# A change to a kernel

A Trainium2 kernel in raw Bass. Each change is traced through the code before it is run; then its result is given, and at the end why.

## The inputs

The reference program's inputs, by name, type and shape:

~~~text
L0_attn_x: float32 [4, 512, 128]
L0_attn_ln_g: float32 [128]
L0_attn_ln_b: float32 [128]
L0_attn_mh_g: float32 [8, 64]
L0_attn_mh_b: float32 [8, 64]
L0_attn_W_up_l: float32 [256, 128]
L0_attn_b_up_l: float32 [256]
L0_attn_W_up_r: float32 [512, 128]
L0_attn_b_up_r: float32 [512]
L0_attn_W_down: float32 [128, 512]
L0_attn_b_down: float32 [128]
L0_attn_conv_w: float32 [4]
L0_attn_conv_b: float32 []
L0_attn_W_skip: float32 [512, 256]
L0_attn_b_skip: float32 [512]
L0_attn_W_i: float32 [8, 256]
L0_attn_b_i: float32 [8]
L0_attn_W_f: float32 [8, 256]
L0_attn_b_f: float32 [8]
L0_attn_W_o: float32 [512, 256]
L0_attn_b_o: float32 [512]
L0_attn_W_q: float32 [512, 256]
L0_attn_b_q: float32 [512]
L0_attn_W_k: float32 [512, 256]
L0_attn_b_k: float32 [512]
L0_attn_W_v: float32 [512, 256]
L0_attn_b_v: float32 [512]
L0_ffn_w_router: float32 [128, 8]
L0_ffn_w1: float32 [8, 128, 512]
L0_ffn_b1: float32 [8, 512]
L0_ffn_w2: float32 [8, 512, 128]
L0_ffn_b2: float32 [8, 128]
~~~

## The kernel

This version passes the check below. Parts that the changes do not touch are left out, as marked.

~~~python
import math
from contextlib import ExitStack
import concourse.bass as bass
from concourse import mybir
F32 = mybir.dt.float32
F32R = mybir.dt.float32r
BF16 = mybir.dt.bfloat16
I32 = mybir.dt.int32
U32 = mybir.dt.uint32
ALU = mybir.AluOpType
ACT = mybir.ActivationFunctionType
AX_X = mybir.AxisListType.X
P = 128
D = 128
NT = 16
NB = 4
NC = 4
S = NC * P
NE = 8
F = 512
FC = F // P
# ... lines 22 to 27 stand in the diff
HID = H * HD
NP_ = H // 2
EARLY = NT - 4
# ... lines 31 to 34 left out
FROWS = 4
CAP = 15.0
NEG = -1.0e30
CONST = {}
# ... lines 39 to 41 left out
    CONST[_n] = (_at, _w)
    _at += _w
NCONST = _at
FIRST, KEPT = CONST["mask"][0], CONST["sel"][0]
# ... lines 46 to 52 left out
class Steps:
    def __init__(self, eng, sem):
        self.eng, self.sem, self.base, self.n = eng, sem, 0, 0
    def did(self, ins):
        ins.then_inc(self.sem, 1)
        self.n += 1
    def do(self, ins):
        self.did(ins)
        self.eng.wait_ge(self.sem, self.base + self.n)
    def settle(self):
        self.eng.wait_ge(self.sem, self.base + self.n)
    def loop(self, i, per):
        self.before = self.base + self.n
        self.base, self.n, self.per = self.before + i * per, 0, per
    def looped(self, count):
        assert self.n == self.per, (self.n, self.per)
        self.base, self.n = self.before + count * self.per, 0
# ... lines 70 to 80 stand in the diff
        def sem(name):
            return ctx.enter_context(nc.semaphore(name))
        bank = [ctx.enter_context(nc.psum_tensor(f"bank{i}", [P, 512], F32)) for i in range(8)]
        with ExitStack() as first:
            def whole(name, shape):
                return first.enter_context(nc.sbuf_tensor(name, shape, F32))
# ... lines 87 to 90 left out
            WURT = whole("WURT", [P, HID])
            WCT = whole("WCT", [P, 256])
            whole("UNDER_XTL", [P, 512])
# ... lines 94 to 100 stand in the diff
        WQL, WKL, WSKL = (sb(name, [P, 2, HID], F32R) for name in ("WQL", "WKL", "WSKL"))
        WVL, WOL, WURL = (sb(name, [P, HID], F32R) for name in ("WVL", "WOL", "WURL"))
        WCL = sb("WCL", [P, 256], F32R)
        XTL, XCL = sb("XTL", [P, 512], F32R), sb("XCL", [P, 2, 512], F32R)
        X = sb("X", [P, NT, D])
        K = sb("K", [P, KEPT])
# ... lines 107 to 130 left out
        def row(name, w):
# ... lines 132 to 136 left out
        ident = const("ident")
        XN0 = sb("XN0", [P, NT, SLOT])
        XN = [XN0, XN1]
        XNT = sb("XNT", [P, 4, 512])
        ST = sb("ST", [P, NT, 6])
        LNA = sb("LNA", [P, 8, NT])
        EX = sb("EX", [P, NT, NE])
        OH = sb("OH", [P, NT, NE])
        RT = sb("RT", [P, 8, NT])
# ... lines 146 to 153 left out
        FILL1 = sb("FILL1", [P, FROWS, SLOT])
        TRIB, ONESB, OHB = sb("TRIB", [P, P], BF16), sb("ONESB", [P, P], BF16), sb("OHB", [P, 4, NE], BF16)
        CT = sb("CT", [P, 16, NE])
        ROWF = sb("ROWF", [P, 24])
        POS = sb("POS", [P, NT], U32)
# ... lines 159 to 164 stand in the diff
        YB = sb("YB", [P, RING, D])
        QKT = sb("QKT", [P, 8, 512])
        QT, KT = QKT[:, 0:4, :], QKT[:, 4:8, :]
        FILL = QKT[:, :, :].rearrange("p a n -> p (a n)")[:, 0:NBLK * SLOT].rearrange("p (k w) -> p k w", w=SLOT)
        YG = QT.rearrange("p a (t d) -> p (a t) d", d=D)
# ... lines 170 to 200 left out
        RTH = sb("RTH", [P, HID])
        xn_flat = XN0[:, :, :].rearrange("p t w -> p (t w)")
# ... lines 203 to 208 stand in the diff
        w1r_flat = W1R[:, :, :].rearrange("p i n -> p (i n)")
        H2 = w1r_flat[:, 0:HID].rearrange("p (h d) -> p h d", h=H)
        SQ = w1r_flat[:, HID:2 * HID].rearrange("p (h d) -> p h d", h=H)
# ... lines 212 to 214 left out
        OUT = sb("OUT", [P, HID])
        B2R = OUT[:, :].rearrange("p (j d) -> p j d", j=RING)
        OUTT = sb("OUTT", [P, FC, P])
        CREDIT = sb("CREDIT", [1, 13])
        x_loaded = [sem(f"x_loaded_{q}") for q in range(4)]
        first_loaded, consts_loaded, cols_loaded = sem("first_loaded"), sem("consts_loaded"), sem("cols_loaded")
        ffn_loaded, folds_loaded, attn_loaded = sem("ffn_loaded"), sem("folds_loaded"), sem("attn_loaded")
        router_sum, router_ready = sem("router_sum"), sem("router_ready")
# ... lines 223 to 229 stand in the diff
            return [sem(f"{name}_{f}") for f in range(2)]
        def per_ffn_ring(name, n=RING):
            return [[sem(f"{name}_{f}_{i}") for i in range(n)] for f in range(2)]
        var_ready, rstd_ready, xn_ready = per_ffn("var_ready"), per_ffn("rstd_ready"), per_ffn("xn_ready")
        shift_ready = per_ffn("shift_ready")
        xt_full, xt_copied, logits_full = per_ffn("xt_full"), per_ffn("xt_copied"), per_ffn("logits_full")
# ... lines 236 to 247 stand in the diff
        w2_loaded, w_high, w_low = sem("w2_loaded"), sem("w_high"), sem("w_low")
        xt_high, xc_high, xc_low = sem("xt_high"), sem("xc_high"), sem("xc_low")
        a_var, a_rstd, z_ready, first_z_ready = sem("a_var"), sem("a_rstd"), sem("z_ready"), sem("first_z_ready")
        pj_full, pj_free = sem("pj_full"), [sem(f"pj_free_{i}") for i in range(2)]
        tr_full, tr_free = sem("tr_full"), sem("tr_free")
        tanh_ready, xc_ready, rows_ready = sem("tanh_ready"), sem("xc_ready"), sem("rows_ready")
        rth_ready, m3_ready = sem("rth_ready"), sem("m3_ready")
        dm_full, dm_free, st_full, pt_ready = sem("dm_full"), sem("dm_free"), sem("st_full"), sem("pt_ready")
        hv_full, hv_read, cs_ready, qs_ready = sem("hv_full"), sem("hv_read"), sem("cs_ready"), sem("qs_ready")
        cen_ready, sq_ready, hvar_ready = sem("cen_ready"), sem("sq_ready"), sem("hvar_ready")
        hn_ready, outg_ready = sem("hn_ready"), sem("outg_ready")
        PJ = bank[0:2]
        TR, DM = bank[2], bank[3]
# ... lines 261 to 263 left out
        LATE_LOGITS, LATE_RANKS = bank[6], bank[7]
# ... lines 265 to 274 left out
        def pj_full_at(b, use):
            return pj_full, b * NPJ + pj_uses(b).index(use) + 1
        def pj_read_at(b, use):
            return pj_free[pj_bank(use)], b * (NPJ // 2) + pj_uses(b).index(use) // 2 + 2
# ... lines 279 to 286 left out
        def tr_read_at(b, use):
            return tr_free, tr_at(b, use) + 1
# ... lines 289 to 303 left out
        GROUPS = [[(0, NT // 2), (NT // 2, NT)], [(0, NT - 4), (NT - 4, NT)]]
        TAIL = NBLK // RING * RING
        @block.sync
        def _(sp):
            for q in range(4):
                sp.dma_start(X[:, 4 * q:4 * q + 4, :], x_v[:, 4 * q:4 * q + 4, :]).then_inc(x_loaded[q], 16)
            sp.wait_ge(fill_made, 1)
            sp.dma_start(slots[0].rearrange("(p k) w -> p k w", p=P), FILL).then_inc(slots_filled[0], 16)
            sp.dma_start(COLS[:, :], colpack).then_inc(cols_loaded, 16)
            sp.dma_start(BROWS[0:1, :], rowpack[0:NBROW].unsqueeze(0)).then_inc(cols_loaded, 16)
            sp.dma_start(ROWS[:, :], rowpack[NBROW:NBROW + NROW].partition_broadcast(P)).then_inc(cols_loaded, 16)
            sp.dma_start(K[:, FIRST:], consts[:, FIRST:KEPT]).then_inc(consts_loaded, 16)
            sp.dma_start(W1[:, :, :], w1).then_inc(ffn_loaded, 16)
            sp.dma_start(W2[:, :, :, :], w2).then_inc(ffn_loaded, 16)
            sp.dma_start(B2[:, :, :], b2.partition_broadcast(P)).then_inc(ffn_loaded, 16)
            for f in range(2):
# ... lines 320 to 334 stand in the diff
                    sp.wait_ge(xbt_full[f], k + 1)
                    sp.wait_ge(idx_copied[f], k + 1)
                    if f == 1 and j == AHEAD - RING:
                        sp.wait_ge(eid_ready[f], 2)
                        sp.wait_ge(scattered[f], 16 * (NT - EARLY))
                    load_block(k + RING, j, row_of(k + RING))
                if f == 0:
                    sp.wait_ge(scattered[f], 16 * NT)
                else:
                    sp.wait_ge(eid_ready[f], 1)
                first = [row_of(j) for j in range(RING)]
                if f == 1:
                    sp.wait_ge(scattered_early, 16 * EARLY)
                for j in range(RING):
                    load_block(j, j, first[j])
                with sp.Fori(0, TAIL // RING - 1) as n:
                    for j in range(RING):
                        turn(RING * n + j, j, n)
                for k in range(TAIL - RING, NBLK):
# ... lines 354 to 366 stand in the diff
            step = Steps(pool, pool_step)
            step.did(g.memset(MHALF[:, :], -0.5))
            def count(at, pattern, base, per_partition):
# ... lines 370 to 383 left out
            def rstd(f, group):
                lo, hi = GROUPS[f][group]
# ... lines 386 to 389 left out
            def scatter(f, lo, hi, done):
                for t in range(lo, hi):
                    g.indirect_dma_start(out=slots[f], out_offset=bass.IndirectOffsetOnAxis(ap=POS[:, t:t + 1], axis=0),
                                         in_=XN[f][:, t, :], in_offset=None).then_inc(done, 16)
            def ffn(f):
                if f == 0:
                    pool.wait_ge(first_loaded, 32)
                    g.tensor_copy(FILL[:, :, D], const("fill")).then_inc(fill_made, 1)
# ... lines 398 to 402 left out
                    pool.wait_ge(slots_filled[0], 16)
                    pool.wait_ge(pos_ready[0], 1)
                    pool.wait_ge(xn_ready[0], NT)
# ... lines 406 to 419 stand in the diff
                pool.wait_ge(a_var, 2 * b + 2)
# ... lines 421 to 424 left out
            def sequence(b, last):
# ... lines 426 to 434 left out
                    return
# ... lines 436 to 443 stand in the diff
                scatter(1, AMID, EARLY, scattered_early)
# ... lines 445 to 453 left out
        def _(act):
            a = nc.scalar
            act.dma_start(K[:, 0:FIRST], consts[:, 0:FIRST]).then_inc(first_loaded, 16)
# ... lines 457 to 460 left out
            def xn_channels(f, q):
# ... lines 462 to 464 left out
                elif q < 3:
                    act.wait_ge(*pj_full_at(NB - 1, f"xt{q}"))
# ... lines 467 to 470 left out
                a.activation(XNT[:, q, :], bank[q % 2][:, :], ACT.Copy).then_inc(done, 1)
# ... lines 472 to 482 stand in the diff
            def copy_w1(k, e):
# ... lines 484 to 486 left out
                if k >= RING:
                    act.wait_ge(y_ready[1], k - RING + 1)
                a.activation(B2R[:, k % RING, :], B2[:, e, :], ACT.Copy)
                a.activation(W1R[:, k % 2, :], W1[:, e, :], ACT.Copy).then_inc(w1_copied[1], 1)
            experts = []
            def ffn(f):
# ... lines 493 to 497 left out
                if f == 0:
# ... lines 499 to 505 stand in the diff
                    act.wait_ge(consts_loaded, 16)
                    a.activation(IDB[:, :], ident, ACT.Copy)
# ... lines 508 to 515 left out
                    a.activation(WCH[:, :], bank[5][:, 0:256], ACT.Copy).then_inc(w_high, 1)
                    act.wait_ge(fold_full, 4)
                    act.wait_ge(skip_bias_ready, 1)
                    for high, i in ((WURH, 6), (WVH, 7), (WOH, 4)):
                        a.activation(high[:, :], bank[i][:, :], ACT.Copy).then_inc(w_high, 1)
                def x_block(k, j):
                    act.wait_ge(xbt_full[f], k + 1)
# ... lines 523 to 529 stand in the diff
                def turn(k, j, n):
                    if not (isinstance(k, int) and k + 2 >= NBLK):
                        x_block(k + 2, (j + 2) % RING)
                    if not (isinstance(k, int) and k + 1 >= NBLK):
                        relu(k + 1, (j + 1) % RING)
# ... lines 535 to 538 left out
                relu(0, 0)
# ... lines 540 to 547 stand in the diff
            def head_silu(b):
                act.wait_ge(xc_ready, b + 1)
                for j in range(2):
                    act.wait_ge(*pj_full_at(b, f"x{j}"))
# ... lines 552 to 554 left out
                act.wait_ge(*pj_read_at(b, "x0"))
                act.wait_ge(*pj_read_at(b, "x1"))
# ... lines 557 to 560 left out
            def head_gates(b):
                act.wait_ge(*pj_full_at(b, "gates"))
# ... lines 563 to 614 left out
            def chunk(b, c, last):
# ... lines 616 to 637 left out
                if c < NC - 1:
# ... lines 639 to 644 stand in the diff
                if c == 2 and not last:
# ... lines 646 to 692 left out
        def _(pe):
            t_ = nc.tensor
            def mm(o, l, r, start=True, stop=True):
                return t_.matmul(o, l, r, start=start, stop=stop, skip_group_check=True)
# ... lines 697 to 700 left out
            def xn_channels(f, q):
                if f == 0:
                    pe.wait_ge(x_loaded[q], 16)
                else:
                    pe.wait_ge(*tr_read_at(q, "d3"))
                if f == 1 and q == 3:
                    pe.wait_ge(*pj_read_at(NB - 1, "lg"))
                elif f == 1:
                    pj_wait(NB - 1, f"xt{q}")
# ... lines 710 to 716 stand in the diff
            def logits(f, q):
                if f == 0:
                    dst = bank[3]
                    pe.wait_ge(xt_copied[f], q + 1)
                    pe.wait_ge(router_ready, 1)
                else:
                    dst = LATE_LOGITS
                    pe.wait_ge(xt_copied[f], 1)
                    pe.wait_ge(hv_read, NB * NC + 1)
# ... lines 726 to 728 left out
            def early_logits(q):
                pe.wait_ge(*pj_read_at(NB - 1, f"xt{q}"))
# ... lines 731 to 756 left out
            def ffn(f):
# ... lines 758 to 769 left out
                else:
# ... lines 771 to 785 left out
                    for i, w, bias in ((7, WVT, "bv"), (4, WOT, "bo")):
                        for j in range(2):
                            mm(bank[i][:, :], FOLD[:, j, :], w[:, j, :], j == 0, False)
                        mm(bank[i][:, :], ident[0:1, :], row(bias, HID)[0:1, :], False, True).then_inc(fold_full, 1)
# ... lines 790 to 799 left out
                    pe.wait_ge(w2_loaded, 16)
# ... lines 801 to 814 stand in the diff
                    pe.wait_ge(relu_dve[f], k + 1)
                    if not (isinstance(k, int) and k < 2):
                        pe.wait_ge(y_ready[f], k - 1)
# ... lines 818 to 841 left out
            def head_z(b):
                dst = pj_wait(b, "z")
                first = isinstance(b, int) and b == 0
# ... lines 845 to 853 left out
            def head_x(b):
                pe.wait_ge(xt_high, b + 1)
                for j in range(2):
                    at = slice(j * P, (j + 1) * P)
# ... lines 858 to 876 left out
            def head_qk(b, high, low, name, between=None, at_=1):
                if name == "q":
                    pe.wait_ge(xc_high, b + 1)
                for m in range(4):
# ... lines 881 to 883 left out
                    at = slice(m * P, (m + 1) * P)
# ... lines 885 to 909 left out
            def project(b, c, what):
                at = slice(c * P, (c + 1) * P)
# ... lines 912 to 934 left out
            def scores(b, c):
# ... lines 936 to 938 left out
                for m in range(4):
                    for hf in range(2):
                        rows = slice(hf * HD, (hf + 1) * HD)
# ... lines 942 to 945 left out
            def from_state(b, c):
# ... lines 947 to 953 left out
                for m in range(4):
                    for hf in range(2):
                        rows = slice(hf * HD, (hf + 1) * HD)
                        mm(NB_[hf][:, m * 65:(m + 1) * 65], QS[rows, m, :], CS[rows, m, :], m == 0, False)
            def to_state(b, c):
# ... lines 959 to 961 left out
                for h in range(H):
                    rows = slice((h % 2) * HD, (h % 2 + 1) * HD)
# ... lines 964 to 1042 left out
            def sequence(b, last):
                for c in range(NC):
                    chunk(b, c, last)
                if last:
# ... lines 1047 to 1051 left out
                    pe.wait_ge(roots_ready, NB * NC)
# ... lines 1053 to 1063 left out
                down_out(b, 3)
            ffn(0)
# ... lines 1066 to 1072 stand in the diff
            head_z(0)
            spin(3)
# ... lines 1075 to 1092 left out
        def _(dve):
            v = nc.vector
            step = Steps(dve, dve_step)
            do, did = step.do, step.did
            def bc(ap, shape):
                return ap.unsqueeze(len(ap.shape)).to_broadcast(shape)
            def moments(st, w, n):
# ... lines 1100 to 1102 left out
                did(v.tensor_scalar(w[:, 0, :], w[:, 0, :], 0.5, None, ALU.mult))
                do(v.scalar_tensor_tensor(out=w[:, 1, :], in0=w[:, 1, :], scalar=0.25, in1=w[:, 1, :],
# ... lines 1105 to 1122 stand in the diff
            def router():
                dve.wait_ge(router_sum, 1)
                v.scalar_tensor_tensor(out=WRC[:, :], in0=bank[3][:, 2 * P:2 * P + NE], scalar=-1.0 / D, in1=WR[:, :],
                                       op0=ALU.mult, op1=ALU.add).then_inc(router_ready, 1)
            def shift(f, group):
                lo, hi = GROUPS[f][group]
# ... lines 1129 to 1131 left out
            def ffn(f):
# ... lines 1133 to 1135 left out
                    layer_moments(0, 0)
                layer_moments(f, 1)
# ... lines 1138 to 1155 stand in the diff
                do(v.tensor_tensor(OH[:, lo:hi, :], logits, bc(RT[:, 0, lo:hi], [P, n, NE]), ALU.is_equal))
                rev = const("rev").unsqueeze(1).to_broadcast([P, n, NE])
                do(v.tensor_tensor(OH[:, lo:hi, :], OH[:, lo:hi, :], rev, ALU.mult))
                do(v.tensor_reduce(RT[:, 1, lo:hi], OH[:, lo:hi, :], AX_X, ALU.max))
                v.tensor_tensor(onehot, rev, bc(RT[:, 1, lo:hi], [P, n, NE]), ALU.is_equal)\
# ... lines 1161 to 1173 stand in the diff
                did(v.tensor_scalar(CT[:, 0, :], const("rev"), -float(REGION * P), float(NE * REGION * P), ALU.mult, ALU.add))
                do(v.tensor_copy(TOTE[:, :, 0:EARLY], EARLY_RANKS[:, n:2 * n].rearrange("p (t e) -> p e t", e=NE)))
# ... lines 1176 to 1178 left out
            def early_route():
                n = EARLY * NE
                do(v.tensor_tensor(INCL[:, :, :], INCL[:, :, :], TOTE[:, :, :], ALU.subtract))
                do(v.tensor_tensor(INCL[:, :, :], INCL[:, :, :], bc(CT[:, 0, :], [P, NE, NT]), ALU.add))
                do(v.tensor_tensor(RK[:, 0:EARLY, :], EARLY_RANKS[:, 0:n].rearrange("p (t e) -> p t e", e=NE),
                                   INCL[:, :, 0:EARLY].rearrange("p e t -> p t e"), ALU.add))
# ... lines 1185 to 1190 stand in the diff
                do(v.tensor_reduce(CT[:, 2, :], CMP[:, :, :], AX_X, ALU.add))
                do(v.tensor_scalar(CT[:, 2, :], CT[:, 2, :], -1.0, None, ALU.add))
# ... lines 1193 to 1213 left out
            def rows(at, n, first):
# ... lines 1215 to 1219 left out
            def late_route():
                n = NT - EARLY
                lgt = LATE_LOGITS[:, EARLY * NE:NT * NE].rearrange("p (t e) -> p t e", e=NE)
                did(v.tensor_tensor(CT[:, 10, :], CT[:, 0, :], CT[:, 1, :], ALU.add))
# ... lines 1224 to 1237 stand in the diff
                                   const("thr").unsqueeze(1).to_broadcast([P, NE, NT]), ALU.is_gt))
                do(v.tensor_reduce(CT[:, 6, :], CMP[:, :, :], AX_X, ALU.add))
# ... lines 1240 to 1250 left out
            def first_route():
# ... lines 1252 to 1269 left out
                                   INCL[:, :, :].rearrange("p e t -> p t e"), ALU.add))
                do(v.tensor_tensor(RK[:, :, :], RK[:, :, :], OH[:, :, :], ALU.mult))
# ... lines 1272 to 1278 stand in the diff
                do(v.tensor_reduce(EIDF[:, :], BE[:, :, :], AX_X, ALU.add))
# ... lines 1280 to 1282 left out
            def copy_w1(f, k, j):
# ... lines 1284 to 1288 left out
                v.tensor_copy(W1R[:, j % 2, :], W1[:, e, :]).then_inc(w1_copied[f], 1)
            def blocks(f):
                def copy_idx(k, j):
# ... lines 1292 to 1312 stand in the diff
                    if within(1):
                        relu(k + 1, (j + 1) % RING)
# ... lines 1315 to 1324 left out
                    over_blocks(dve, turn)
# ... lines 1326 to 1343 stand in the diff
                dve.wait_ge(counted, 1)
# ... lines 1345 to 1432 left out
            def norm_moments(b):
                for j in range(4):
                    did(v.bn_stats(SA[:, j, :], X[:, bass.ds(b * 4 + j, 1), :].rearrange("p a d -> p (a d)")))
                step.settle()
                moments(SA, LA, D)
                v.tensor_scalar(LA[:, 5, :], LA[:, 3, :], 1.0 + 1e-6, 1e-11, ALU.mult, ALU.add).then_inc(a_var, 1)
                v.tensor_scalar(LA[:, 4, :], LA[:, 3, :], 1e-5, None, ALU.add).then_inc(a_var, 1)
                xs = X[:, bass.ds(b * 4, 4), :]
                do(v.tensor_tensor(UB[:, :, :], xs, bc(LA[:, 0, :], [P, 4, D]), ALU.subtract))
            def scale_norm(b):
                dve.wait_ge(a_rstd, 2 * b + 1)
                halves = [(0, 2, first_z_ready), (2, 4, z_ready)] if isinstance(b, int) else [(0, 4, z_ready)]
                for lo, hi, ready in halves:
                    v.tensor_tensor(ZB[:, lo:hi, 1:], UB[:, lo:hi, 1:], bc(LA[:, 7, lo:hi], [P, hi - lo, D - 1]),
                                    ALU.mult).then_inc(ready, 1)
# ... lines 1448 to 1456 left out
            def low_weights():
                dve.wait_ge(w_high, 5)
                did(v.tensor_tensor(WQL[:, :, :], WQT[:, :, :], WQH[:, :, :].bitcast(F32), ALU.subtract))
                dve.wait_ge(w_high, 6)
                did(v.scalar_tensor_tensor(out=WKL[:, :, :], in0=WKT[:, :, :], scalar=HD ** -0.5,
                                           in1=WKH[:, :, :].bitcast(F32), op0=ALU.mult, op1=ALU.subtract))
                dve.wait_ge(w_high, 7)
                did(v.tensor_tensor(WSKL[:, :, :], WSKT[:, :, :], WSKH[:, :, :].bitcast(F32), ALU.subtract))
                step.settle()
                v.memset(CREDIT[:, 0:1], 0.0).then_inc(w_low, 1)
            def low_xt(b):
                dve.wait_ge(xt_high, b + 1)
                v.tensor_tensor(XTL[:, :], PJ[0][:, :], XTH[:, :].bitcast(F32), ALU.subtract).then_inc(pj_free[0], 1)
# ... lines 1470 to 1565 left out
            def norm_products(b, c):
# ... lines 1567 to 1570 left out
                dve.wait_ge(*pj_read_at(b, f"s{c}"))
                v.tensor_tensor(flat, flat, SK[c], ALU.add).then_inc(hn_ready, 1)
            def gate(b, c):
                dve.wait_ge(hn_ready, b * NC + c + 2)
                dve.wait_ge(*pj_read_at(b, f"r{c}"))
# ... lines 1576 to 1578 left out
                 .then_inc(outg_ready, 1)
# ... lines 1580 to 1586 stand in the diff
                    weigh(b, c, 0)
# ... lines 1588 to 1668 left out
def _shape_constants(np):
    k = np.zeros((P, NCONST), np.float32)
    def put(name, a):
        at, w = CONST[name]
# ... lines 1673 to 1690 left out
def kernel(**inputs):
# ... lines 1692 to 1708 left out
    rows = np.concatenate([a["b_v"], a["b_o"], a["b_up_r"], a["b_skip"], a["mh_b"].ravel(), a["mh_g"].ravel(),
# ... lines 1710 to 1725 left out
        args.append(nc.dram_tensor(name, v.shape, _mybir.dt.from_np(v.dtype), kind="ExternalInput").ap())
# ... lines 1727 to 1730 left out
~~~

## The check

Each version is built for the chip and then run in the instruction-level simulator with its race detector on. The run must end, and the outputs must be finite and agree with the reference within bounds. A version can fail by a data race, a semaphore race, a deadlock, NaN or inf, wrong values, a read of memory that it has not written, or a refusal by the build. The simulator fills memory that was never written with NaN and refuses most reads of bytes that still belong to an earlier tile.

## Change 1, to the kernel above

~~~diff
--- before.py
+++ after.py
@@ -22,6 +22,8 @@
 NBLK = NT + NE - 1
 W1C = F + FC
 SLOT = D + 1
+SHARE = SLOT + D
+SLOT1 = SHARE + 1
 RING = 4
 H = 8
 HD = 64
@@ -70,11 +72,10 @@
 def macaron(nc, x, consts, colpack, rowpack, w_router, w1, w2, b2, wul, wult, wurt, wqt, wkt, wskt, wvt, wot,
             wift, wdt, out):
     x_v = x.rearrange("(t p) d -> p t d", p=P)
-    out_v = out.rearrange("(t p) d -> p t d", p=P)
     NFILL = -(-NSLOT // FROWS)
-    slots = [nc.dram_tensor(f"slots_{f}", [n * P, SLOT], F32, kind="Internal").ap()
-             for f, n in enumerate((NBLK, NFILL * FROWS))]
-    by_token = [nc.dram_tensor(f"by_token_{f}", [NT * P + NBLK * P, D], F32, kind="Internal").ap() for f in range(2)]
+    slots = [nc.dram_tensor(f"slots_{f}", [n * P, w], F32, kind="Internal").ap()
+             for f, (n, w) in enumerate(((NBLK, SLOT), (NFILL * FROWS, SLOT1)))]
+    by_token = nc.dram_tensor("by_token", [NT * P + NBLK * P, D], F32, kind="Internal").ap()
     with ExitStack() as ctx:
         def sb(name, shape, dt=F32):
             return ctx.enter_context(nc.sbuf_tensor(name, shape, dt))
@@ -94,7 +95,7 @@
             XC = whole("XC", [P, 2, 512])
         with ExitStack() as second:
             second.enter_context(nc.sbuf_tensor("BEFORE_XN1", [P, NE * FC * D + 4 * HID], F32))
-            XN1 = second.enter_context(nc.sbuf_tensor("XN1", [P, NT, SLOT], F32))
+            XN1 = second.enter_context(nc.sbuf_tensor("XN1", [P, NT, SLOT1], F32))
         WQH, WKH, WSKH = (sb(name, [P, 2, HID], F32R) for name in ("WQH", "WKH", "WSKH"))
         XCH = sb("XCH", [P, 2, 512], F32R)
         WVH, WOH, WURH, XTH = (sb(name, [P, HID], F32R) for name in ("WVH", "WOH", "WURH", "XTH"))
@@ -159,6 +160,7 @@
         MHALF = sb("MHALF", [P, NT])
         XB = sb("XB", [P, RING, SLOT])
         IDX = sb("IDX", [P, RING], U32)
+        PB = sb("PB", [P, RING])
         XBT = sb("XBT", [P, 2, P])
         W1R = sb("W1R", [P, 2, W1C])
         HT = sb("HT", [P, 2, FC, P])
@@ -203,6 +205,10 @@
         OT = xn_flat[:, 0:2 * HID].rearrange("p (i n) -> p i n", i=2)
         GR23 = sb("GR23", [P, 2, HID])
         GR = [xn_flat[:, 2 * HID:3 * HID], xn_flat[:, 3 * HID:4 * HID], GR23[:, 0, :], GR23[:, 1, :]]
+        XB1 = xn_flat[:, 2 * HID:2 * HID + RING * SLOT1].rearrange("p (j w) -> p j w", w=SLOT1)
+        XBS = [XB, XB1]
+        def x_at(f, t):
+            return XN1[:, t, SLOT:SHARE] if f == 1 and t >= NT - 2 else X[:, t, :]
         SK = [HT[:, i, :, :].rearrange("p c t -> p (c t)") for i in range(2)] + [SK23[:, i, :] for i in range(2)]
         DT = WVT[:, :, :].rearrange("p i (m t) -> p i m t", t=P)
         PT = WOT[:, :, :].rearrange("p i (m t) -> p i m t", t=P)
@@ -223,7 +229,7 @@
         cleared, constants_cast = sem("cleared"), sem("constants_cast")
         counted, picks_ready = sem("counted"), sem("picks_ready")
         bif_scaled, bif_full, carry_ready = sem("bif_scaled"), sem("bif_full"), sem("carry_ready")
-        fill_made, out_stored = sem("fill_made"), sem("out_stored")
+        fill_made = sem("fill_made")
         slots_filled = [sem(f"slots_filled_{f}") for f in range(2)]
         dve_step, pool_step = sem("dve_step"), sem("pool_step")
         def per_ffn(name):
@@ -236,12 +242,13 @@
         shifted, exp_ready, onehot_ready = per_ffn("shifted"), per_ffn("exp_ready"), per_ffn("onehot_ready")
         ranks_full, pos_ready, scattered = per_ffn("ranks_full"), per_ffn("pos_ready"), per_ffn("scattered")
         scattered_early, roots_ready = sem("scattered_early"), sem("roots_ready")
+        x_copied, share_ready = [sem(f"x_copied_{i}") for i in range(2)], sem("share_ready")
         eid_ready, xb_loaded = per_ffn("eid_ready"), per_ffn_ring("xb_loaded")
         xbt_full, xbt_copied, w1_copied = per_ffn("xbt_full"), per_ffn("xbt_copied"), per_ffn("w1_copied")
         idx_copied = per_ffn("idx_copied")
         h_full, relu_act, relu_dve = per_ffn("h_full"), per_ffn("relu_act"), per_ffn("relu_dve")
         y_full, y_ready, y_sent = per_ffn("y_full"), per_ffn("y_ready"), per_ffn_ring("y_sent")
-        y_loaded, ffn_done = per_ffn_ring("y_loaded"), per_ffn("ffn_done")
+        y_loaded, ffn_done = [sem(f"y_loaded_{q}") for q in range(4)], sem("ffn_done")
         folds_ready, fold_full, folds_split = sem("folds_ready"), sem("fold_full"), sem("folds_split")
         skip_bias_ready = sem("skip_bias_ready")
         attn_consts = sem("attn_consts")
@@ -320,15 +327,21 @@
                 if f == 1:
                     for i in range(NFILL):
                         rows = slots[1][i * FROWS * P:(i + 1) * FROWS * P, :]
-                        sp.dma_start(rows.rearrange("(p k) w -> p k w", p=P), FILL1[:, :, :]).then_inc(slots_filled[1], 16)
+                        rows = rows.rearrange("(p k) w -> p k w", p=P)
+                        for at in (0, SLOT):
+                            sp.dma_start(rows[:, :, at:at + SLOT], FILL1[:, :, :]).then_inc(slots_filled[1], 16)
                     sp.wait_ge(*pj_full_at(NB - 1, "s3"))
+                    sp.wait_ge(*tr_read_at(NB - 2, "d3"))
+                    sp.dma_start(XN1[:, 0:EARLY, SLOT:SHARE], X[:, 0:EARLY, :]).then_inc(x_copied[0], 16)
                     sp.dma_start(W2[:, :, :, :], w2).then_inc(w2_loaded, 16)
+                    sp.wait_ge(*tr_read_at(NB - 1, "d1"))
+                    sp.dma_start(XN1[:, EARLY:NT - 2, SLOT:SHARE], X[:, EARLY:NT - 2, :]).then_inc(x_copied[1], 16)
                 def row_of(k):
                     if f == 1:
                         return sp.value_load(ROWNO[0:1, bass.ds(k, 1)], min_val=0, max_val=(NSLOT - 1) * P)
                     return k * P
                 def load_block(k, j, row):
-                    sp.dma_start(XB[:, j, :], slots[f][bass.ds(row, P), :]).then_inc(xb_loaded[f][j], 16)
+                    sp.dma_start(XBS[f][:, j, :], slots[f][bass.ds(row, P), :]).then_inc(xb_loaded[f][j], 16)
                 def turn(k, j, n):
                     if isinstance(k, int) and k + RING >= NBLK:
                         return
@@ -354,13 +367,10 @@
                     turn(k, k % RING, k // RING)
                 for j in range(RING):
                     sp.wait_ge(y_sent[f][j], 16 * len(range(j, NBLK, RING)))
-                for q in range(4):
-                    sp.dma_start(YG[:, 4 * q:4 * q + 4, :], by_token[f][512 * q:512 * (q + 1), :]
-                                 .rearrange("(t p) d -> p t d", p=P)).then_inc(y_loaded[f][q], 16)
-            for g in range(4):
-                sp.wait_ge(ffn_done[1], 4 * g + 4)
-                sp.dma_start(out_v[:, 4 * g:4 * g + 4, :], X[:, 4 * g:4 * g + 4, :]).then_inc(out_stored, 16)
-            sp.wait_ge(out_stored, 64)
+                if f == 0:
+                    for q in range(4):
+                        sp.dma_start(YG[:, 4 * q:4 * q + 4, :], by_token[512 * q:512 * (q + 1), :]
+                                     .rearrange("(t p) d -> p t d", p=P)).then_inc(y_loaded[q], 16)
         @block.gpsimd
         def _(pool):
             g = nc.gpsimd
@@ -406,14 +416,21 @@
                     scatter(0, 0, NT, scattered[0])
                 else:
                     pool.wait_ge(pos_ready[1], 2)
+                    pool.wait_ge(share_ready, 2)
+                    pool.wait_ge(x_copied[1], 16)
+                    pool.wait_ge(*tr_read_at(NB - 1, "d3"))
                     pool.wait_ge(xn_ready[1], NT)
                     scatter(1, EARLY, NT, scattered[1])
                 for k in range(NBLK):
                     j = k % RING
                     pool.wait_ge(y_ready[f], k + 1)
-                    g.indirect_dma_start(out=by_token[f], bounds_check=NT * P - 1, oob_is_err=False,
-                                         out_offset=bass.IndirectOffsetOnAxis(ap=IDX[:, j:j + 1], axis=0),
-                                         in_=YB[:, j, :], in_offset=None).then_inc(y_sent[f][j], 16)
+                    number = bass.IndirectOffsetOnAxis(ap=IDX[:, j:j + 1], axis=0)
+                    if f == 0:
+                        ins = g.indirect_dma_start(out=by_token, out_offset=number, in_=YB[:, j, :], in_offset=None)
+                    else:
+                        ins = g.indirect_dma_start(out=out, out_offset=number, in_=YB[:, j, :], in_offset=None,
+                                                   bounds_check=NT * P - 1, oob_is_err=False)
+                    ins.then_inc(y_sent[f][j], 16)
             def norms(b):
                 pool.wait_ge(a_var, 2 * b + 1)
                 g.tensor_tensor(LA[:, 7, :], LA[:, 5, :], MHALF[:, 0:4], ALU.pow).then_inc(a_rstd, 1)
@@ -436,8 +453,10 @@
                 pool.wait_ge(*pj_full_at(b, "s3"))
                 token_numbers(1)
                 roots(b, 2)
-                pool.wait_ge(slots_filled[1], 16 * NFILL)
+                pool.wait_ge(slots_filled[1], 32 * NFILL)
+                pool.wait_ge(x_copied[0], 16)
                 pool.wait_ge(pos_ready[1], 1)
+                pool.wait_ge(share_ready, 1)
                 pool.wait_ge(xn_ready[1], EARLY)
                 scatter(1, 0, AMID, scattered_early)
                 roots(b, 3)
@@ -472,11 +491,13 @@
             def layer_norm(f, group):
                 act.wait_ge(shift_ready[f], group + 1)
                 for t in range(*GROUPS[f][group]):
-                    a.activation(XN[f][:, t, 0:D], X[:, t, :], ACT.Identity, scale=LNA[:, 5, t:t + 1],
+                    if f == 1 and t == NT - 2:
+                        exponentials(1, EARLY, NT)
+                    a.activation(XN[f][:, t, 0:D], x_at(f, t), ACT.Identity, scale=LNA[:, 5, t:t + 1],
                                  bias=LNA[:, 6, t:t + 1]).then_inc(xn_ready[f], 1)
-            def exponentials(f):
-                act.wait_ge(shifted[f], 1)
-                a.activation(EX[:, :, :], EX[:, :, :], ACT.Exp).then_inc(exp_ready[f], 1)
+            def exponentials(f, lo, hi):
+                act.wait_ge(shifted[f], 2 if lo else 1)
+                a.activation(EX[:, lo:hi, :], EX[:, lo:hi, :], ACT.Exp).then_inc(exp_ready[f], 1)
             def first_experts():
                 act.wait_ge(eid_ready[1], 1)
                 return [act.value_load(EID[0:1, k:k + 1], min_val=0, max_val=NE - 1) for k in range(AHEAD)]
@@ -499,7 +520,7 @@
                     layer_norm(0, 0)
                 layer_norm(f, 1)
                 if f == 0:
-                    exponentials(0)
+                    exponentials(0, 0, NT)
                     for dst, src in ((WQT[:, :, :], wqt), (WKT[:, :, :], wkt), (WSKT[:, :, :], wskt),
                                      (WDT[:, :, :], wdt)):
                         act.dma_start(dst, src).then_inc(attn_loaded, 16)
@@ -523,7 +544,7 @@
                     a.activation(XBT[:, j % 2, :], bank[j % 2][:, 0:P], ACT.Copy).then_inc(xbt_copied[f], 1)
                 def relu(k, j):
                     act.wait_ge(h_full[f], 2 * k + 1)
-                    for c in range(2):
+                    for c in range(2 + f):
                         ins = a.activation(HT[:, j % 2, c, :], bank[2 + j % 2][:, c * P:(c + 1) * P], ACT.Relu,
                                            bias=W1R[:, j % 2, F + c:F + c + 1])
                     ins.then_inc(relu_act[f], 1)
@@ -540,8 +561,6 @@
                 if f == 1:
                     copy_w1(2, experts[2])
                 over_blocks(act, turn)
-                if f == 1:
-                    exponentials(1)
             def head_in(b):
                 act.wait_ge(*pj_full_at(b, "z"))
                 a.activation(XTH[:, :], PJ[0][:, :], ACT.Copy).then_inc(xt_high, 1)
@@ -639,6 +658,7 @@
                     take(*nxt, "s")
                 elif last:
                     layer_norm(1, 0)
+                    exponentials(1, 0, EARLY)
                 if last and c == 2:
                     xn_channels(1, 0)
                     xn_channels(1, 1)
@@ -710,7 +730,7 @@
                 elif q >= 2:
                     pe.wait_ge(xt_copied[f], q - 1)
                 for j in range(4):
-                    ins = t_.transpose(bank[q % 2][:, j * P:(j + 1) * P], X[:, 4 * q + j, :], ident)
+                    ins = t_.transpose(bank[q % 2][:, j * P:(j + 1) * P], x_at(f, 4 * q + j), ident)
                 ins.then_inc(pj_full if f == 1 and q < 3 else xt_full[f], 1)
                 if f == 1 and q == 3:
                     spin(3)
@@ -801,14 +821,15 @@
                 pe.wait_ge(eid_ready[f], 1)
                 def turn_x(k, j, n):
                     pe.wait_ge(xb_loaded[f][j], 16 * (n + 1))
-                    t_.transpose(bank[j % 2][:, 0:P], XB[:, j, 0:D], ident).then_inc(xbt_full[f], 1)
+                    t_.transpose(bank[j % 2][:, 0:P], XBS[f][:, j, 0:D], ident).then_inc(xbt_full[f], 1)
                 def up(k, j):
                     pe.wait_ge(xbt_copied[f], k + 1)
                     pe.wait_ge(w1_copied[f], k + 1)
+                    first = 2 + f
                     for c in range(FC):
-                        ins = mm(bank[2 + j % 2 + 2 * (c // 2)][:, (c % 2) * P:(c % 2 + 1) * P],
-                                 W1R[:, j % 2, c * P:(c + 1) * P], XBT[:, j % 2, :])
-                        if c % 2:
+                        at, i = (2, c) if c < first else (4, c - first)
+                        ins = mm(bank[at + j % 2][:, i * P:(i + 1) * P], W1R[:, j % 2, c * P:(c + 1) * P], XBT[:, j % 2, :])
+                        if c in (first - 1, FC - 1):
                             ins.then_inc(h_full[f], 1)
                 def down(k, j, e):
                     pe.wait_ge(relu_act[f], k + 1)
@@ -1066,7 +1087,7 @@
             spin(14)
             pe.wait_ge(y_sent[0][(NBLK - 1) % RING], 16 * ((NBLK - 1) // RING + 1))
             spin(12)
-            pe.wait_ge(y_loaded[0][0], 16)
+            pe.wait_ge(y_loaded[0], 16)
             spin(13)
             pe.wait_ge(a_var, 1)
             spin(9)
@@ -1105,18 +1126,18 @@
                                           op0=ALU.mult, op1=ALU.mult))
                 do(v.scalar_tensor_tensor(out=w[:, 3, :], in0=w[:, 2, :], scalar=1.0 / n, in1=w[:, 1, :],
                                           op0=ALU.mult, op1=ALU.add))
-            def combine(f, q):
-                dve.wait_ge(y_loaded[f][q], 16)
+            def combine(q):
+                dve.wait_ge(y_loaded[q], 16)
                 for t in range(4 * q, 4 * q + 4):
                     v.scalar_tensor_tensor(out=X[:, t, :], in0=YG[:, t, :], scalar=RT[:, 3, t:t + 1],
-                                           in1=X[:, t, :], op0=ALU.mult, op1=ALU.add).then_inc(ffn_done[f], 1)
-                dve.wait_ge(ffn_done[f], 4 * q + 4)
+                                           in1=X[:, t, :], op0=ALU.mult, op1=ALU.add).then_inc(ffn_done, 1)
+                dve.wait_ge(ffn_done, 4 * q + 4)
             def layer_moments(f, group):
                 lo, hi = GROUPS[f][group]
                 for t in range(lo, hi):
                     if f == 0 and t % 4 == 0:
                         dve.wait_ge(x_loaded[t // 4], 16)
-                    did(v.bn_stats(ST[:, t, :], X[:, t, :]))
+                    did(v.bn_stats(ST[:, t, :], x_at(f, t)))
                 step.settle()
                 moments(ST[:, lo:hi, :], LNA[:, :, lo:hi], D)
                 v.tensor_scalar(LNA[:, 4, lo:hi], LNA[:, 3, lo:hi], 1e-5, None, ALU.add).then_inc(var_ready[f], 1)
@@ -1138,18 +1159,20 @@
                 if f == 0:
                     shift(0, 0)
                     first_route()
-                    shares(0)
+                    shares(0, 0, NT)
                     attn_setup()
                 else:
                     late_route()
                 blocks(f)
-            def shares(f):
-                dve.wait_ge(exp_ready[f], 1)
-                did(v.tensor_reduce(RT[:, 2, :], EX[:, :, :], AX_X, ALU.add))
-                step.settle()
-                do(v.reciprocal(RT[:, 3, :], RT[:, 2, :]))
-                did(v.tensor_scalar(RT[:, 3, :], RT[:, 3, :], 0.5, None, ALU.mult))
-                step.settle()
+            def shares(f, lo, hi):
+                dve.wait_ge(exp_ready[f], 2 if lo else 1)
+                do(v.tensor_reduce(RT[:, 2, lo:hi], EX[:, lo:hi, :], AX_X, ALU.add))
+                do(v.reciprocal(RT[:, 3, lo:hi], RT[:, 2, lo:hi]))
+                if f == 0:
+                    do(v.tensor_scalar(RT[:, 3, lo:hi], RT[:, 3, lo:hi], 0.5, None, ALU.mult))
+                else:
+                    dve.wait_ge(*pj_full_at(NB - 1, "s3"))
+                    v.tensor_scalar(XN1[:, lo:hi, SHARE], RT[:, 3, lo:hi], 0.5, None, ALU.mult).then_inc(share_ready, 1)
             def choose(f, lo, hi, logits, onehot):
                 n = hi - lo
                 do(v.tensor_reduce(RT[:, 0, lo:hi], logits, AX_X, ALU.max))
@@ -1161,13 +1184,16 @@
                     .then_inc(onehot_ready[f], 1)
             def below_top(lo, hi, logits):
                 return v.tensor_tensor(EX[:, lo:hi, :], logits, bc(RT[:, 0, lo:hi], [P, hi - lo, NE]), ALU.subtract)
-            def scale_logits(f):
-                v.tensor_tensor(EX[:, :, :], EX[:, :, :], bc(LNA[:, 5, :], [P, NT, NE]), ALU.mult).then_inc(shifted[f], 1)
+            def scale_logits(f, lo, hi):
+                v.tensor_tensor(EX[:, lo:hi, :], EX[:, lo:hi, :], bc(LNA[:, 5, lo:hi], [P, hi - lo, NE]), ALU.mult)\
+                    .then_inc(shifted[f], 1)
             def early_choice():
                 lgt = EARLY_LOGITS[:, 0:EARLY * NE].rearrange("p (t e) -> p t e", e=NE)
                 dve.wait_ge(*pj_full_at(NB - 1, "lg"))
                 choose(1, 0, EARLY, lgt, OH[:, 0:EARLY, :])
                 below_top(0, EARLY, lgt).then_inc(pj_free[pj_bank("lg")], 1)
+                dve.wait_ge(*pj_read_at(NB - 1, "lg"))
+                scale_logits(1, 0, EARLY)
             def early_firsts():
                 n = EARLY * NE
                 dve.wait_ge(*pj_full_at(NB - 1, "rk"))
@@ -1185,6 +1211,7 @@
                 do(v.tensor_tensor(RK[:, 0:EARLY, :], RK[:, 0:EARLY, :], OH[:, 0:EARLY, :], ALU.mult))
                 do(v.tensor_reduce(RT[:, 4, 0:EARLY], RK[:, 0:EARLY, :], AX_X, ALU.add))
                 v.tensor_copy(POS[:, 0:EARLY], RT[:, 4, 0:EARLY]).then_inc(pos_ready[1], 1)
+                shares(1, 0, EARLY)
             def early_full():
                 do(v.tensor_tensor(CMP[:, :, :], bc(CT[:, 1, :], [P, NE, NT]),
                                    const("thr").unsqueeze(1).to_broadcast([P, NE, NT]), ALU.is_ge))
@@ -1224,14 +1251,15 @@
                 dve.wait_ge(logits_full[1], 1)
                 choose(1, EARLY, NT, lgt, OHB[:, :, :])
                 shift(1, 1)
-                did(below_top(EARLY, NT, lgt))
-                step.settle()
+                do(below_top(EARLY, NT, lgt))
+                scale_logits(1, EARLY, NT)
                 dve.wait_ge(ranks_full[1], 1)
                 do(v.tensor_tensor(RK[:, EARLY:NT, :], LATE_RANKS[:, 0:n * NE].rearrange("p (t e) -> p t e", e=NE),
                                    CT[:, 10, :].unsqueeze(1).to_broadcast([P, n, NE]), ALU.add))
                 do(v.tensor_tensor(RK[:, EARLY:NT, :], RK[:, EARLY:NT, :], OHB[:, :, :], ALU.mult))
                 do(v.tensor_reduce(RT[:, 4, EARLY:NT], RK[:, EARLY:NT, :], AX_X, ALU.add))
                 v.tensor_copy(POS[:, EARLY:NT], RT[:, 4, EARLY:NT]).then_inc(pos_ready[1], 1)
+                shares(1, EARLY, NT)
                 do(v.tensor_tensor(CT[:, 5, :], LATE_RANKS[:, n * NE:(n + 1) * NE], CT[:, 1, :], ALU.add))
             def late_counts():
                 do(v.tensor_tensor(CMP[:, :, :], bc(CT[:, 5, :], [P, NE, NT]),
@@ -1272,7 +1300,7 @@
                 do(v.tensor_reduce(RT[:, 4, :], RK[:, :, :], AX_X, ALU.add))
                 v.tensor_copy(POS[:, :], RT[:, 4, :]).then_inc(pos_ready[f], 1)
                 do(below_top(0, NT, logits))
-                scale_logits(0)
+                scale_logits(0, 0, NT)
                 gate_masks()
                 do(v.tensor_tensor(BE[:, :, :], bc(const("blk"), [P, 24, NE]),
                                    EB[:, 1, :].unsqueeze(1).to_broadcast([P, 24, NE]), ALU.is_ge))
@@ -1292,21 +1320,32 @@
                     dve.wait_ge(xbt_full[f], k + 1)
                     if not (isinstance(k, int) and k < RING):
                         dve.wait_ge(y_sent[f][j], 4 * (k - j))
+                    idx = v.tensor_copy(IDX[:, j:j + 1], XBS[f][:, j, D:D + 1])
                     if f == 0:
-                        v.tensor_copy(IDX[:, j:j + 1], XB[:, j, D:D + 1]).then_inc(idx_copied[f], 1)
+                        idx.then_inc(idx_copied[f], 1)
                     else:
-                        at = CONST["fill"][0]
-                        v.tensor_tensor(IDX[:, j:j + 1], XB[:, j, D:D + 1], K[:, bass.ds(k + at, 1)], ALU.min)\
+                        v.tensor_copy(PB[:, j:j + 1], XB1[:, j, SHARE:SLOT1])
+                        dve.wait_ge(w1_copied[f], k + 1)
+                        v.scalar_tensor_tensor(out=B2R[:, j, :], in0=B2R[:, j, :], scalar=XB1[:, j, SHARE:SLOT1],
+                                               in1=XB1[:, j, SLOT:SHARE], op0=ALU.mult, op1=ALU.add)\
                             .then_inc(idx_copied[f], 1)
                 def relu(k, j):
                     dve.wait_ge(h_full[f], 2 * k + 2)
-                    for c in range(2):
-                        ins = v.tensor_scalar(HT[:, j % 2, 2 + c, :], bank[4 + j % 2][:, c * P:(c + 1) * P],
-                                              W1R[:, j % 2, F + 2 + c:F + 3 + c], 0.0, ALU.add, ALU.max)
+                    first = 2 + f
+                    for c in range(first, FC):
+                        at = (c - first) * P
+                        ins = v.tensor_scalar(HT[:, j % 2, c, :], bank[4 + j % 2][:, at:at + P],
+                                              W1R[:, j % 2, F + c:F + c + 1], 0.0, ALU.add, ALU.max)
                     ins.then_inc(relu_dve[f], 1)
                 def add_b2(k, j):
                     dve.wait_ge(y_full[f], k + 1)
-                    v.tensor_tensor(YB[:, j, :], bank[6 + j % 2][:, 0:D], B2R[:, j, :], ALU.add).then_inc(y_ready[f], 1)
+                    if f == 0:
+                        ins = v.tensor_tensor(YB[:, j, :], bank[6 + j % 2][:, 0:D], B2R[:, j, :], ALU.add)
+                    else:
+                        dve.wait_ge(idx_copied[f], k + 1)
+                        ins = v.scalar_tensor_tensor(out=YB[:, j, :], in0=bank[6 + j % 2][:, 0:D], scalar=PB[:, j:j + 1],
+                                                     in1=B2R[:, j, :], op0=ALU.mult, op1=ALU.add)
+                    ins.then_inc(y_ready[f], 1)
                 def turn(k, j, n):
                     def within(i):
                         return not (isinstance(k, int) and k + i >= NBLK)
@@ -1326,18 +1365,15 @@
                 else:
                     late_blocks()
                     over_blocks(dve, turn, after=(late_rows,))
-                if f == 0:
-                    low_weights()
-                else:
-                    scale_logits(1)
-                    shares(1)
-                combine(f, 0)
-                if f == 0:
-                    norm_moments(0)
-                    scale_norm(0)
-                    low_xt(0)
+                if f == 1:
+                    return
+                low_weights()
+                combine(0)
+                norm_moments(0)
+                scale_norm(0)
+                low_xt(0)
                 for q in range(1, 4):
-                    combine(f, q)
+                    combine(q)
             def gate_masks():
                 def where(i):
                     return WHERE[:, i:i + 1]
@@ -1580,7 +1616,11 @@
             def update_x(b, c):
                 dve.wait_ge(*tr_full_at(b, f"d{c}"))
                 t = X[:, bass.ds(b * 4 + c, 1), :].rearrange("p a d -> p (a d)")
-                v.tensor_tensor(t, t, TR[:, 0:D], ALU.add).then_inc(tr_free, 1)
+                to = t
+                if isinstance(b, int) and b == NB - 1 and c >= 2:
+                    dve.wait_ge(*pj_full_at(b, "s3"))
+                    to = x_at(1, 4 * b + c)
+                v.tensor_tensor(to, t, TR[:, 0:D], ALU.add).then_inc(tr_free, 1)
             def chunk(b, c, last):
                 more = c < NC - 1
                 if c:
~~~

### Trace

1. Hunks in order.
 - Constants: SLOT = 129, SHARE = 257, SLOT1 = 258. `slots_1` rows become 258 wide, and `by_token` becomes one tensor.
 - `XN1` grows to 16×258 floats. `PB` is new, and `XB1` is a view of `XN0`. `x_at` sends tiles 14 and 15 to `XN1`.
 - Semaphores: `out_stored` is gone, `x_copied` and `share_ready` are new, `y_loaded` shrinks from 8 to 4, `ffn_done` from 2 to 1.
 - SP: two fills per chunk, two X copies, `XBS`, and no final gather or store.
 - Pool: new waits before the scatters; the f = 1 result scatters to `out`.
 - ACT: exponentials are split early/late; relu covers 2+f columns.
 - PE: `x_at`, `XBS`, and an h split of 3+1 for f = 1.
 - DVE: `shares` and `scale_logits` are split; `copy_idx`, `relu`, `add_b2` and `update_x` change.

2. Slot fill. `for at in (0, SLOT)` writes columns 0..128 and 129..257, which is all 258. Each chunk adds 32 and Pool waits `32 * NFILL`. The two DMAs are disjoint. The scatter source `XN[f][:, t, :]` is 258 wide for f = 1, matching the slot row, so widths agree.

3. Is every byte of an XN1 row written before its scatter?
 - Columns 0..127 come from `layer_norm` (`xn_ready`).
 - Column 128 comes from `token_numbers(1)` on Pool.
 - Columns 129..256 come from the X copies (tiles 0..11 by `x_copied[0]`, 12 and 13 by `x_copied[1]`) and from `update_x` (14 and 15).
 - Column 257 comes from `shares` (`share_ready`).
 - The early scatter waits `x_copied[0]` 16, `share_ready` 1 and `xn_ready` 12. The late one waits `share_ready` 2, `x_copied[1]`, `tr_read_at(NB - 1, "d3")` and `xn_ready` 16. All five sources are waited on.

4. Are the copies taken from finished X? Tiles 0..11 belong to sequences 0..2, whose last update is `tr_read_at(NB - 2, "d3")`. Tiles 12 and 13 are chunks 0 and 1 of the last sequence, and the wait names d1. Both waits precede their DMAs on SP.

5. What lies under the larger XN1? `BEFORE_XN1` is 4096+2048 = 6144 floats, exactly WQH, WKH, WSKH, XCH and the four 512-wide tensors. XN1 is 6144..10272. WQL, WKL and WSKL are 6144..9216, WVL reaches 9728, WOL 10240, WURL 10752. The old end was 8208, so the growth newly meets WSKL, WVL, WOL and 32 columns of WURL. Every new write is held by `pj_full_at(NB - 1, "s3")`: SP before the copies, DVE in `shares` and in `update_x`. Whether chunk 3's v, o and r projections come before s3 stands in unprinted `pj_uses` and `project` lines. The TensorE page of the Trainium skill says matmuls complete in program order, so a full s3 covers anything issued before it. Nothing printed puts those uses later.

6. XB1 is `xn_flat[1024:2056]`, inside 16×129 = 2064. It covers GR[0] and GR[1]; OT ends at 1024. Could a load overwrite a gate still being read? SP waits `eid_ready[1]` and `scattered_early` at 16·12 before `load_block`. Pool issues `scatter(1, AMID, EARLY, ...)` after `roots(b, 3)`, which needs the norm statistics of chunk 3. Gates of chunks 0 and 1 should lie before that on DVE, though the body of `chunk` is only partly printed.

7. Blocks on DVE, f = 1.
 - k = 0: `copy_idx` waits `xbt_full` 1, copies IDX and PB, waits `w1_copied[1]` 1, then forms B2R·share + x. ACT writes B2R before the W1R copy that carries the increment, on one FIFO queue.
 - `add_b2(0)` waits `idx_copied` 1 and forms matmul·PB + B2R. That is share·(y + b2) + x, the required result.
 - k = 4 reuses slot 0: ACT's `copy_w1` waits `y_ready` 1, and `copy_idx` waits `y_sent` 16, so IDX, PB and B2R are free. SP reloads XB1 slot 0 only after `idx_copied` 1, now placed on the last reader of that slot.
 - k = 22: j = 2, `y_sent` wait 80 = 16·5, five earlier uses of slot 2.

8. Does the added `w1_copied` wait close a cycle? `copy_w1(2, ...)` stands before ACT's `over_blocks`, so a turn presumably copies k+3, the middle of which is unprinted. For blocks below AHEAD, DVE's `copy_idx(k+2)` would then need ACT's copy of block k+2 from an earlier turn, which needs relu of block k and, for block 4, `y_ready` k - 1, both done on DVE in earlier turns; later blocks are copied by DVE itself in an earlier turn. No cycle shows on that reading.

9. Split 3+1. For f = 1, c = 0..2 fill 384 columns of bank 2/3 and c = 3 fills 128 of bank 4/5. Increments come at c = 2 and 3, giving 2k+1 and 2k+2. ACT reads three pieces and DVE one, at W1R column F+3. Each is a single started matmul, so clearing the bank's bits loses no sum. For f = 0 the old split returns.

10. Exponentials. The early half is in ACT's last chunk, c = 3, and waits `shifted[1]` 1. DVE raises that in `early_choice` after "lg"; "lg" needs xt0..xt2 copied by ACT. `xn_channels(1, 0)` and `(1, 1)` are printed under c == 2; the place of q = 2 is left out. Placed after this exponential it would deadlock, but nothing printed shows that. `scale_logits` reads LNA row 5, whose wait would be inside `shift`; the place of `shift(1, 0)` relative to `early_choice` is left out too. Late half: `shift(1, 1)` precedes `scale_logits(1, EARLY, NT)`, and ACT reaches the exponential after tiles 12 and 13, which need only that shift. DVE's late `shares` follows. Late order holds.

11. Scatter numbers. For f = 0 the bound is dropped, but `by_token` has 2048+2944 rows, and the fill numbers previously served as its extra rows. Only rows below 2048 are read back. For f = 1 the `min` is gone, yet `bounds_check=NT * P - 1` drops fillers. The old `min` against "fill" implies the FILL1 number is not smaller than a filler; its memset is unprinted. It also lands in column 257 as the filler row's share; its products with b2 and the matmul result are discarded with the row, and only an extreme value could overflow.

12. Removed store: results now leave by Pool, and SP still waits every `y_sent[1][j]`, 16·6 for j = 0..2 and 16·5 for j = 3. Removed `combine(1)` had waits only for removed gathers. Semaphore count falls. PB costs 16 bytes per partition; XN1 overlays existing space. Operands of the new `scalar_tensor_tensor` are legal: one PSUM tensor input at most, all from partition 0.

13. Weighing: no printed line shows a fault. The riskiest new access is XN1 over the low weights, closed by the s3 waits; next come the unprinted position of `xn_channels(1, 2)` and the order of `shift(1, 0)`. The forecast is a pass, with a race or deadlock in the unprinted order as the alternative.

Verdict before the run: it passes the check (chance of passing: 71 in 100).

### Result

The version passed the check. It also gave the right result on a Trainium2 chip.

## Why change 1 passed

A near version failed with a data race:

~~~text
PsumBankConflict: PSUM bank conflict (core 0): DVE READ(bank4) and the earlier Activation READ(bank4) both use PSUM bank 4, partitions 0-31, and nothing orders them: the earlier instruction is Activation instruction #508 and engine DVE is only synchronized with Activation instructions through #504.
Prior Instruction I-1541 : ACT Activation wait:S[h_full_1]>=2 out=[dt.float32@HT_set+256:[[1024, 128], [1, 128]]] in=[dt.float32@bank4_set:[[512, 128], [1, 128]], dt.float32@W1R_set+514:[[1032, 128], [1, 1]], 1, 0] func=ActivationFunctionType.Relu  update:S[relu_act_1]++1
[cut]
~~~

From that version to this one:

~~~diff
--- before.py
+++ after.py
@@ -545,11 +545,7 @@
                 def relu(k, j):
                     act.wait_ge(h_full[f], 2 * k + 1)
-                    for c in range(2):
+                    for c in range(2 + f):
                         ins = a.activation(HT[:, j % 2, c, :], bank[2 + j % 2][:, c * P:(c + 1) * P], ACT.Relu,
                                            bias=W1R[:, j % 2, F + c:F + c + 1])
-                    if f == 1:
-                        act.wait_ge(h_full[f], 2 * k + 2)
-                        ins = a.activation(HT[:, j % 2, 2, :], bank[4 + j % 2][:, 0:P], ACT.Relu,
-                                           bias=W1R[:, j % 2, F + 2:F + 3])
                     ins.then_inc(relu_act[f], 1)
                 def turn(k, j, n):
@@ -830,8 +826,9 @@
                     pe.wait_ge(xbt_copied[f], k + 1)
                     pe.wait_ge(w1_copied[f], k + 1)
+                    first = 2 + f
                     for c in range(FC):
-                        ins = mm(bank[2 + j % 2 + 2 * (c // 2)][:, (c % 2) * P:(c % 2 + 1) * P],
-                                 W1R[:, j % 2, c * P:(c + 1) * P], XBT[:, j % 2, :])
-                        if c % 2:
+                        at, i = (2, c) if c < first else (4, c - first)
+                        ins = mm(bank[at + j % 2][:, i * P:(i + 1) * P], W1R[:, j % 2, c * P:(c + 1) * P], XBT[:, j % 2, :])
+                        if c in (first - 1, FC - 1):
                             ins.then_inc(h_full[f], 1)
                 def down(k, j, e):
@@ -1335,7 +1332,9 @@
                 def relu(k, j):
                     dve.wait_ge(h_full[f], 2 * k + 2)
-                    for c in range(f, 2):
-                        ins = v.tensor_scalar(HT[:, j % 2, 2 + c, :], bank[4 + j % 2][:, c * P:(c + 1) * P],
-                                              W1R[:, j % 2, F + 2 + c:F + 3 + c], 0.0, ALU.add, ALU.max)
+                    first = 2 + f
+                    for c in range(first, FC):
+                        at = (c - first) * P
+                        ins = v.tensor_scalar(HT[:, j % 2, c, :], bank[4 + j % 2][:, at:at + P],
+                                              W1R[:, j % 2, F + c:F + c + 1], 0.0, ALU.add, ALU.max)
                     ins.then_inc(relu_dve[f], 1)
                 def add_b2(k, j):
~~~

The change moves one more of the four ReLU pieces to ACT for f = 1, and that is where it could most easily have broken. The near version left the banks as they were: pieces 2 and 3 both lay in bank 4 (even j). ACT read piece 2 from `bank[4 + j % 2][:, 0:P]`, and DVE read piece 3 from the same bank, each after only `h_full[f], 2 * k + 2`. The message names the ACT read: `S[h_full_1]>=2` (k = 0), output `HT_set+256` (piece 2), bias `W1R_set+514` (F + 2). The DVE instruction is cut; likely it is the `tensor_scalar` of piece 3.

The passing version regroups in `up`: `at, i = (2, c) if c < first else (4, c - first)` with `first = 2 + f`. Pieces 0 to 2 fill columns 0 to 383 of bank 2/3, read only by ACT's relu; piece 3 fills columns 0 to 127 of bank 4/5, read only by DVE's relu. The increments at c = 2 and c = 3 keep the two waits right.

The rule is in the message and on the Trainium skill's PSUM page: two engines may not access one bank and quadrant at once, reads against reads included. By that page the near version could be harmed on a chip too; not run there.

The trace in hindsight. Step 9 decided it: it recounts the 3+1 split rightly, but asks about lost sums, not two engines reading one bank; step 13 ranks another access first.

Step 3: "All five sources are waited on": the waits it lists cover four of them; none is for column 128, which Pool writes in `token_numbers(1)`, a body left out.

Step 5: "newly meets WSKL": the old end 8208 already covered 16 floats past 8192. "Every new write is held" by s3: `layer_norm` writes too, and its printed wait is `shift_ready`.

Step 11: "previously served as its extra rows": the old scatter had `bounds_check=NT * P - 1` for both f.

Step 12: "had waits only for removed gathers": `combine` also waited on `ffn_done`.

Steps 5, 6, 8, 10 and 11 rested partly on left-out lines; the pass settles the doubts about `xn_channels(1, 2)`, `shift(1, 0)` and the gates for that run.

To carry over. When part of a matmul result's evacuation moves from one engine to another, check that the pieces are regrouped so that no two engines read the same PSUM bank and quadrant unordered, and that the producer's increments follow the new grouping.
